# Attention pipeline: new unit order in ORDER, a twelve-deep probability buffer, and shifted places for weighing, copying and normalising

A Trainium2 kernel in raw Bass, reviewed for correctness before it was run.

## The reference

~~~python
import numpy as np
import jax
import jax.numpy as jnp
def _softmax(x, axis=-1):
    return jax.nn.softmax(x, axis=axis)
def _gelu(x):
    return jax.nn.gelu(x, approximate=True)
def _silu(x):
    return jax.nn.silu(x)
def _sigmoid(x):
    return jax.nn.sigmoid(x)
def _layernorm(x, axis=-1, eps=1e-05):
    m = jnp.mean(x, axis=axis, keepdims=True)
    v = jnp.var(x, axis=axis, keepdims=True)
    return (x - m) / jnp.sqrt(v + eps)
def _scatter_add(tgt, idx, src, axis=0):
    return tgt.at[idx].add(src)
def _segment_sum(src, seg, n):
    return jax.ops.segment_sum(src, seg, n)
kernel_name = 'mk_macaron_d1_jaxref_r8_9ff5e4'
def setup_inputs(seed: int=0):
    np.random.seed(seed)
    _w = jnp.asarray
    def _L0_attn_setup():
        import jax, jax.numpy as jnp
        import numpy as np
        import math
        D_MODEL = 128
        N_HEADS = 16
        HEAD_DIM = D_MODEL // N_HEADS
        LAMBDA_INIT = 0.8 - 0.6 * math.exp(-0.3 * 0)
        EPS = 1e-06
        def _rope_cache(seq_len, head_dim, dtype):
            half = head_dim // 2
            inv_freq = 1.0 / 10000.0 ** (jnp.arange(half, dtype=jnp.float32) / max(half, 1))
            ang = jnp.arange(seq_len, dtype=jnp.float32)[:, None] * inv_freq[None, :]
            return (jnp.cos(ang).astype(dtype)[None, None], jnp.sin(ang).astype(dtype)[None, None])
        def _apply_rope(x, cos, sin):
            half = x.shape[-1] // 2
            x1, x2 = (x[..., :half], x[..., half:])
            return jnp.concatenate([x1 * cos - x2 * sin, x1 * sin + x2 * cos], axis=-1)
        key = jax.random.key(seed)
        ks = jax.random.split(key, 16)
        B, S, D = (2, 256, D_MODEL)
        s = 0.02
        return {'x': jax.random.normal(ks[0], (B, S, D), jnp.float32), 'Wq': jax.random.normal(ks[1], (2 * D, D), jnp.float32) * s, 'bq': jnp.zeros((2 * D,), jnp.float32), 'Wk': jax.random.normal(ks[2], (2 * D, D), jnp.float32) * s, 'bk': jnp.zeros((2 * D,), jnp.float32), 'Wv': jax.random.normal(ks[3], (D, D), jnp.float32) * s, 'bv': jnp.zeros((D,), jnp.float32), 'Wo': jax.random.normal(ks[4], (D, D), jnp.float32) * s, 'bo': jnp.zeros((D,), jnp.float32), 'head_norm_w': jnp.ones((N_HEADS, HEAD_DIM), jnp.float32), 'lq1': jax.random.normal(ks[5], (N_HEADS, HEAD_DIM), jnp.float32) * 0.1, 'lk1': jax.random.normal(ks[6], (N_HEADS, HEAD_DIM), jnp.float32) * 0.1, 'lq2': jax.random.normal(ks[7], (N_HEADS, HEAD_DIM), jnp.float32) * 0.1, 'lk2': jax.random.normal(ks[8], (N_HEADS, HEAD_DIM), jnp.float32) * 0.1}
    _L0_attn_in = _L0_attn_setup()
    def _L0_ffn_setup():
        import jax, jax.numpy as jnp
        import numpy as np
        DIM = 128
        NUM_EXPERTS = 8
        ACTIVE_EXPERTS = 2
        EXPERT_DIM = 256
        key = jax.random.key(seed)
        k1, k2, k3, k4 = jax.random.split(key, 4)
        x = jax.random.normal(k1, (1, 256, DIM), dtype=jnp.float32)
        gate_w = jax.random.normal(k2, (NUM_EXPERTS, DIM), dtype=jnp.float32) * 0.02
        balance_bias = jnp.zeros((NUM_EXPERTS,), dtype=jnp.float32)
        w1 = jax.random.normal(k3, (NUM_EXPERTS, EXPERT_DIM, DIM), dtype=jnp.float32) * 0.02
        w2 = jax.random.normal(k4, (NUM_EXPERTS, DIM, EXPERT_DIM), dtype=jnp.float32) * 0.02
        return {'x': x, 'gate_w': gate_w, 'balance_bias': balance_bias, 'w1': w1, 'w2': w2}
    _L0_ffn_in = _L0_ffn_setup()
    _d = {'L0_attn_x': _L0_attn_in['x'], 'L0_attn_Wq': _L0_attn_in['Wq'], 'L0_attn_bq': _L0_attn_in['bq'], 'L0_attn_Wk': _L0_attn_in['Wk'], 'L0_attn_bk': _L0_attn_in['bk'], 'L0_attn_Wv': _L0_attn_in['Wv'], 'L0_attn_bv': _L0_attn_in['bv'], 'L0_attn_Wo': _L0_attn_in['Wo'], 'L0_attn_bo': _L0_attn_in['bo'], 'L0_attn_head_norm_w': _L0_attn_in['head_norm_w'], 'L0_attn_lq1': _L0_attn_in['lq1'], 'L0_attn_lk1': _L0_attn_in['lk1'], 'L0_attn_lq2': _L0_attn_in['lq2'], 'L0_attn_lk2': _L0_attn_in['lk2'], 'L0_ffn_gate_w': _L0_ffn_in['gate_w'], 'L0_ffn_balance_bias': _L0_ffn_in['balance_bias'], 'L0_ffn_w1': _L0_ffn_in['w1'], 'L0_ffn_w2': _L0_ffn_in['w2']}
    _x0 = _d['L0_attn_x']
    _d['L0_attn_x'] = jax.random.normal(jax.random.fold_in(jax.random.key(seed), 1), (32, 256, 128), dtype=_x0.dtype)
    del _x0
    return _d
def reference(L0_attn_x, L0_attn_Wq, L0_attn_bq, L0_attn_Wk, L0_attn_bk, L0_attn_Wv, L0_attn_bv, L0_attn_Wo, L0_attn_bo, L0_attn_head_norm_w, L0_attn_lq1, L0_attn_lk1, L0_attn_lq2, L0_attn_lk2, L0_ffn_gate_w, L0_ffn_balance_bias, L0_ffn_w1, L0_ffn_w2):
    def _L0_attn_ref(x, Wq, bq, Wk, bk, Wv, bv, Wo, bo, head_norm_w, lq1, lk1, lq2, lk2):
        import jax, jax.numpy as jnp
        import numpy as np
        import math
        D_MODEL = 128
        N_HEADS = 16
        HEAD_DIM = D_MODEL // N_HEADS
        LAMBDA_INIT = 0.8 - 0.6 * math.exp(-0.3 * 0)
        EPS = 1e-06
        def _rope_cache(seq_len, head_dim, dtype):
            half = head_dim // 2
            inv_freq = 1.0 / 10000.0 ** (jnp.arange(half, dtype=jnp.float32) / max(half, 1))
            ang = jnp.arange(seq_len, dtype=jnp.float32)[:, None] * inv_freq[None, :]
            return (jnp.cos(ang).astype(dtype)[None, None], jnp.sin(ang).astype(dtype)[None, None])
        def _apply_rope(x, cos, sin):
            half = x.shape[-1] // 2
            x1, x2 = (x[..., :half], x[..., half:])
            return jnp.concatenate([x1 * cos - x2 * sin, x1 * sin + x2 * cos], axis=-1)
        B, S, D = x.shape
        H, hd = (N_HEADS, HEAD_DIM)
        dtype = x.dtype
        q = (x @ Wq.T + bq).reshape(B, S, H, 2 * hd).transpose(0, 2, 1, 3)
        k = (x @ Wk.T + bk).reshape(B, S, H, 2 * hd).transpose(0, 2, 1, 3)
        v = (x @ Wv.T + bv).reshape(B, S, H, hd).transpose(0, 2, 1, 3)
        q1, q2 = (q[..., :hd], q[..., hd:])
        k1, k2 = (k[..., :hd], k[..., hd:])
        cos, sin = _rope_cache(S, hd, dtype)
        q1, q2 = (_apply_rope(q1, cos, sin), _apply_rope(q2, cos, sin))
        k1, k2 = (_apply_rope(k1, cos, sin), _apply_rope(k2, cos, sin))
        scale = 1.0 / math.sqrt(hd)
        s1 = jnp.einsum('bhqd,bhkd->bhqk', q1, k1) * scale
        s2 = jnp.einsum('bhqd,bhkd->bhqk', q2, k2) * scale
        causal = jnp.triu(jnp.ones((S, S), bool), k=1)
        neg = jnp.finfo(dtype).min
        s1 = jnp.where(causal, neg, s1)
        s2 = jnp.where(causal, neg, s2)
        a1 = jax.nn.softmax(s1, axis=-1)
        a2 = jax.nn.softmax(s2, axis=-1)
        lam = LAMBDA_INIT + jnp.exp(jnp.sum(lq1 * lk1, -1)) - jnp.exp(jnp.sum(lq2 * lk2, -1))
        attn = a1 - lam.astype(dtype)[None, :, None, None] * a2
        out = jnp.einsum('bhqk,bhkd->bhqd', attn, v)
        rms = jnp.mean(out * out, axis=-1, keepdims=True)
        out = out * jax.lax.rsqrt(rms + EPS)
        out = out * head_norm_w[None, :, None, :]
        out = out * (1.0 - LAMBDA_INIT)
        out = out.transpose(0, 2, 1, 3).reshape(B, S, D)
        return out @ Wo.T + bo
    def _L0_ffn_ref(x, gate_w, balance_bias, w1, w2):
        import jax, jax.numpy as jnp
        import numpy as np
        DIM = 128
        NUM_EXPERTS = 8
        ACTIVE_EXPERTS = 2
        EXPERT_DIM = 256
        B, S, D = x.shape
        T = B * S
        xf = x.reshape(T, D)
        gate_logits = jnp.einsum('td,ed->te', xf, gate_w)
        gate_scores = jax.nn.sigmoid(gate_logits + balance_bias)
        topk_scores, topk_idx = jax.lax.top_k(gate_scores, ACTIVE_EXPERTS)
        topk_scores = topk_scores / (topk_scores.sum(axis=-1, keepdims=True) + 1e-06)
        comb = jnp.zeros((T, NUM_EXPERTS), dtype=x.dtype)
        comb = comb.at[jnp.arange(T)[:, None], topk_idx].add(topk_scores)
        h = jax.nn.silu(jnp.einsum('td,ehd->teh', xf, w1))
        expert_out = jnp.einsum('teh,edh->ted', h, w2)
        out = jnp.einsum('te,ted->td', comb, expert_out)
        return out.reshape(B, S, D)
    x = L0_attn_x
    x = x + 0.5 * _L0_ffn_ref(_layernorm(x, axis=-1), L0_ffn_gate_w, L0_ffn_balance_bias, L0_ffn_w1, L0_ffn_w2)
    x = x + _L0_attn_ref(_layernorm(x, axis=-1), L0_attn_Wq, L0_attn_bq, L0_attn_Wk, L0_attn_bk, L0_attn_Wv, L0_attn_bv, L0_attn_Wo, L0_attn_bo, L0_attn_head_norm_w, L0_attn_lq1, L0_attn_lk1, L0_attn_lq2, L0_attn_lk2)
    x = x + 0.5 * _L0_ffn_ref(_layernorm(x, axis=-1), L0_ffn_gate_w, L0_ffn_balance_bias, L0_ffn_w1, L0_ffn_w2)
    return x
_drawn_inputs = setup_inputs
def setup_inputs(seed=0):
    import zlib
    import numpy as np
    out = dict(_drawn_inputs(seed))
    spreads = {'L0_attn_bq': (0.0, 0.8),
     'L0_attn_bk': (0.0, 0.8),
     'L0_attn_bv': (0.0, 0.1),
     'L0_attn_bo': (0.0, 0.1),
     'L0_attn_head_norm_w': (1.0, 0.2),
     'L0_ffn_balance_bias': (0.0, 2.0)}
    factors = {'L0_attn_Wq': 8.0,
     'L0_attn_Wk': 8.0,
     'L0_attn_lq1': 8.0,
     'L0_attn_lk1': 8.0,
     'L0_attn_lq2': 8.0,
     'L0_attn_lk2': 8.0,
     'L0_ffn_gate_w': 25.721}
    for name, (base, spread) in spreads.items():
        noise = np.random.default_rng([zlib.crc32(name.encode()), seed]).standard_normal(out[name].shape)
        drawn = base * np.exp(spread * noise) if base else spread * noise
        out[name] = jnp.asarray(drawn.astype(out[name].dtype))
    for name, factor in factors.items():
        out[name] = (out[name] * factor).astype(out[name].dtype)
    return out
~~~

## The kernel before

This version passed the check below.

Parts that the change does not touch are left out, as marked.

~~~python
import math
from contextlib import ExitStack
import numpy as np
import concourse.bass as bass
from concourse import mybir
F32 = mybir.dt.float32
BF16 = mybir.dt.bfloat16
U32 = mybir.dt.uint32
ALU = mybir.AluOpType
ACT = mybir.ActivationFunctionType
AX = mybir.AxisListType
P = 128
D = 128
B, S = 32, 256
T = B * S
H, HD = 16, 8
HS = 2 * H
LAMBDA_INIT = 0.8 - 0.6 * math.exp(-0.3 * 0)
RMS_EPS = 1e-6
LN_EPS = 1e-5
SCALE = 1.0 / math.sqrt(HD)
E, EH = 8, 256
MASKED = -1e30
# ... lines 24 to 30 left out
FT = 512
FB = T // FT
FTT = FT // P
HC = E * EH // P
NHT = 8
NUP = 4
NYW = 4
def ffn(nc, tag, x_in, x_out, w):
    with ExitStack() as ctx:
        def sb(name, shape, dt=F32):
            return ctx.enter_context(nc.sbuf_tensor(f"{tag}_{name}", shape, dt))
        def ps(name, shape, dt=F32):
            return ctx.enter_context(nc.psum_tensor(f"{tag}_{name}", shape, dt))
        def sem(name):
            return ctx.enter_context(nc.semaphore(f"{tag}_{name}"))
# ... lines 46 to 99 left out
        LN, GATE = 3, 16
# ... lines 101 to 247 left out
                            wait(dve, comb_ready, at(r, c, 1, 1))
                        nc.vector.tensor_tensor(yw[:, e % NYW], y[:, e % 2],
                                                comb[:, c % 2, :, e:e + 1].to_broadcast([P, FTT, D]),
                                                ALU.mult).then_inc(weighted, 1)
                        if more and e == 0:
                            ln_stats(r, c + 1)
                        if more and e == 1:
                            normalise(r, c + 1)
                        if more and e == 4:
                            logits(r, c + 1)
                        if more and e == 7:
                            gate(r, c + 1)
                blocks(dve, body)
            @block.tensor
            def _(pe):
                def transpose_x(r, c):
                    wait(pe, xn_ready, at(r, c, 1, 1))
                    wait(pe, xt_ready, at(r, c))
                    for t in range(FTT):
                        last = nc.tensor.transpose(xt_ps[:, t * P:(t + 1) * P], xn[:, t], ident[:])
                    last.then_inc(transposed, 1)
                def gate_logits(r, c):
                    wait(pe, xt_ready, at(r, c, 1, 1))
                    wait(pe, z_ready, at(r, c))
                    for t in range(FTT):
                        last = nc.tensor.matmul(gate_ps[:, t], xt[:, c % 2, t * P:(t + 1) * P], gate_w[:],
                                                start=True, stop=True)
                    last.then_inc(logits_done, 1)
                pe.wait_ge(const_step, 3)
                pe.wait_ge(weights_in, 64)
                transpose_x(0, 0)
                gate_logits(0, 0)
                def down(r, c, e):
                    wait(pe, hidden_ready, at(r, c, HC, 2 * e + 2))
                    wait(pe, weighted, at(r, c, E, e - 1))
                    for t in range(FTT):
                        for k in (2 * e, 2 * e + 1):
                            last = nc.tensor.matmul(y[:, e % 2, t], ht[:, k % NHT, t * P:(t + 1) * P], w2[:, k],
                                                    start=(k % 2 == 0), stop=(k % 2 == 1))
                    last.then_inc(expert_done, 1)
                def body(r, c, more):
                    for e in range(E):
                        for k in (2 * e, 2 * e + 1):
                            wait(pe, hidden_ready, at(r, c, HC, k - NUP + 1))
                            nc.tensor.matmul(up[:, k % NUP], w1[:, k * P:(k + 1) * P], xt[:, c % 2],
                                             start=True, stop=True).then_inc(up_done, 1)
                        if e:
                            down(r, c, e - 1)
                        if more and e == 3:
                            transpose_x(r, c + 1)
                        if more and e == 5:
                            gate_logits(r, c + 1)
                    down(r, c, E - 1)
                blocks(pe, body)
NSLOT = 3
NP = 6
TERMS = ((0, 0), (0, 1), (0, 2), (1, 0), (1, 1), (2, 0))
ROWS = len(TERMS) * HD
AUG = 52
QB = S // P
NC4 = 4
VW = 32
ORDER = [("XT", 0), ("S", 0), ("T", 6), ("QK", 0), ("S", 1), ("T", 7), ("QK", 1), ("S", 2), ("T", 8), ("S", 3), ("T", 9),
         ("OT", 0), ("S", 4), ("T", 10), ("OP", 0), ("S", 5), ("T", 11), ("V", 0), ("S", 6), ("T", 0), ("S", 7), ("T", 1),
         ("S", 8), ("NT", 0), ("T", 2), ("S", 9), ("NT", 1), ("T", 3), ("S", 10), ("T", 4), ("S", 11), ("T", 5), ("NM", 0)]
UNITS = {"XT": 1, "QK": 2, "V": 1, "S": 12, "T": 12, "NT": 2, "OT": 1, "OP": 1, "NM": 1}
def offset(kind, u):
    if kind == "T":
        return -1 if u < 6 else -2
    return {"XT": 1, "QK": 1, "V": 1, "S": 0, "NM": 0, "NT": -2, "OT": -3, "OP": -3}[kind]
class Turn:
    def __init__(self, r, c, looped):
        self.r, self.c, self.looped = r, c, looped
    def runs(self, off):
        return self.looped or 0 <= self.c + off < B
    def at(self, off, per=1, add=0):
        return self.r * (3 * per) + ((self.c + off) * per + add)
    def slot(self, off):
        return (self.c + off) % NSLOT
    def uses(self, off, per=1):
        return self.r * per + ((self.c + off) // NSLOT + 1) * per
def turns(engine, body, first):
    start = 4
    for i in range(first, start):
        body(Turn(0, i, False))
    n = (B - 2 - start) // NSLOT
    with engine.Fori(0, n) as r:
        for k in range(NSLOT):
            body(Turn(r, start + k, True))
    for i in range(start + NSLOT * n, B + 3):
        body(Turn(0, i, False))
def attention(nc, tag, x_in, x_out, w):
    stack_q = nc.dram_tensor(f"{tag}_stack_q", (NSLOT, 2, AUG, H, S), BF16).ap()
    stack_k = nc.dram_tensor(f"{tag}_stack_k", (NSLOT, 2, AUG, H, S), BF16).ap()
    max_rows = nc.dram_tensor(f"{tag}_max_rows", (NSLOT, 2 * 3 * H, S), BF16).ap()
    with ExitStack() as ctx:
        def sb(name, shape, dt=F32):
            return ctx.enter_context(nc.sbuf_tensor(f"{tag}_{name}", shape, dt))
        def ps(name, shape, dt=F32):
            return ctx.enter_context(nc.psum_tensor(f"{tag}_{name}", shape, dt))
        def sem(name):
            return ctx.enter_context(nc.semaphore(f"{tag}_{name}"))
        wqk = sb("wqk", [P, 2 * NC4, P])
        bqk = sb("bqk", [P, 2 * NC4])
        wv = sb("wv", [P, D])
        bv = sb("bv", [P, D])
        wo = sb("wo", [P, D])
        bo = sb("bo", [P, D])
        rope = sb("rope", [P, 2, S])
        norm_w = sb("norm_w", [P, D])
        lam_in = sb("lam_in", [P, 4, D])
        lam_prod = sb("lam_prod", [P, 2, D])
        lam_sum = sb("lam_sum", [P, 2, H])
        lam_exp = sb("lam_exp", [P, 2, H])
        stream_w = sb("stream_w", [P, H, 2])
        ident = sb("ident", [P, P])
        ident16 = sb("ident16", [P, P], BF16)
        mask = sb("mask", [P, 2, P], BF16)
        one_rows = sb("one_rows", [16, 3, H * S // 16], BF16)
        zero_rows = sb("zero_rows", [16, 4, H * S // 16], BF16)
# ... lines 368 to 388 left out
        nmax_t = sb("nmax_t", [2 * 3 * H, S], BF16)
        prob = sb("prob", [P, NP, 1024])
        o_t = sb("o_t", [P, 4, 2, S])
        rsum = sb("rsum", [P, QB, HS])
# ... lines 393 to 440 left out
        NORM = 11
        def wait_unit(engine, turn, kind, n):
            wait(engine, pe[kind], turn.at(offset(kind, n), UNITS[kind], n + 1))
        with nc.Block() as block:
            @block.sync
            def _(sp):
# ... lines 447 to 466 left out
                def body(turn):
                    if turn.runs(2) and not (turn.c == -2 and not turn.looped):
                        load_x(turn)
                    if turn.runs(-3):
                        wait_apart(sp, read["OP"], turn.at(-4, 1, 1))
                        sp.dma_start(xr[:, turn.slot(-3)], x_in[bass.ds(turn.at(-3, S), S), :]
                                     .rearrange("(t p) d -> p t d", p=P)).then_inc(xr_in[turn.slot(-3)], 16)
                    if turn.runs(1):
                        k = turn.slot(1)
                        for n, dst in ((0, stack_q), (1, stack_k)):
# ... lines 477 to 484 left out
                        for s in range(2):
                            sp.dma_start(kd[s * AUG:(s + 1) * AUG, k, :, s, :], stack_k[k, s]).then_inc(stack_in[k], 16)
                    if turn.runs(-3):
                        wait_apart(sp, read["OP"], turn.at(-3, 1, 1))
                        wait_apart(sp, stored, turn.at(-3, 16))
                        sp.dma_start(x_out[bass.ds(turn.at(-3, S), S), :].rearrange("(t p) d -> p t d", p=P),
                                     xo[:, turn.slot(-3)]).then_inc(stored, 16)
                    if turn.runs(0):
                        k = turn.slot(0)
                        wait_apart(sp, read["NM"], turn.at(0, 1, 1))
                        sp.dma_start(max_rows[k], nmax_t[:]).then_inc(max_out, 16)
                        wait_apart(sp, max_out, turn.at(0, 16, 16))
# ... lines 497 to 502 left out
            def _(pool):
# ... lines 504 to 508 left out
                                        base=0, pattern=[[-1, P]], channel_multiplier=1)
                nc.gpsimd.affine_select(out=mask[:], in_=mask[:], compare_op=ALU.is_ge, fill=MASKED,
                                        base=0, pattern=[[0, 2], [-1, P]], channel_multiplier=1).then_inc(setup, 1)
                def ln_rstd(turn):
                    wait(pool, ln_step, turn.at(2, 3, 3))
                    nc.gpsimd.tensor_tensor(rstd[:], var_eps[:], minus_half[:], ALU.pow).then_inc(rstd_ready, 1)
                def low_part(turn, n, what):
                    if not turn.runs(1):
                        return
                    if what == "sum":
                        wait(pool, read["QK"], turn.at(1, 2, n + 1))
                        wait(pool, left_step, turn.at(0, 4, n + 1))
                        nc.gpsimd.tensor_tensor(qk[:, n], turned[:, n, 0], turned[:, n, 1], ALU.add).then_inc(qk_ready, 1)
                    elif what == "less high":
                        wait(pool, hi_ready, turn.at(1, 2, n + 1))
                        nc.gpsimd.tensor_tensor(left[:, n], qk[:, n], parts[:, n, 0], ALU.subtract).then_inc(left_step, 1)
                    else:
                        wait(pool, mid_ready, turn.at(1, 2, n + 1))
                        nc.gpsimd.tensor_tensor(parts[:, n, 2], left[:, n], parts[:, n, 1],
                                                ALU.subtract).then_inc(left_step, 1)
                def causal(turn, u):
                    wait_apart(pool, prob_ready, turn.at(offset("T", u), 12, u + 1))
                    p = prob[:, u % NP]
                    p = p.rearrange("k (a q) -> k a q", q=P) if u % 3 == 2 else \
                        p.rearrange("k (a q) -> k a q", q=S)[:, :, 0:P]
                    nc.gpsimd.affine_select(out=p, in_=p, compare_op=ALU.is_ge, fill=0.0, base=0,
                                            pattern=[[0, p.shape[1]], [1, P]], channel_multiplier=-1).then_inc(masked, 1)
                def streams(turn):
                    wait(pool, norm_step, turn.at(-2, NORM, 6))
                    ow = o_w[:].rearrange("p b (h s) d -> p (b h) s d", s=2)
                    of = o[:].rearrange("p b h d -> p (b h) d")
                    nc.gpsimd.tensor_tensor(of, ow[:, :, 0], ow[:, :, 1], ALU.add).then_inc(pool_norm, 1)
                    wait(pool, pool_norm, turn.at(-2, 5, 1))
                    of = o[:].rearrange("p b h d -> p (b h d)")
                    nc.gpsimd.tensor_tensor(o_sq[:].rearrange("p b h d -> p (b h d)"), of, of, ALU.mult).then_inc(pool_norm, 1)
                def scaled(turn):
                    wait(pool, norm_step, turn.at(-3, NORM, NORM))
                    nc.gpsimd.tensor_tensor(o_n[:].rearrange("p b h d -> p (b h) d"), o[:].rearrange("p b h d -> p (b h) d"),
                                            rrms[:].unsqueeze(2).to_broadcast([P, QB * H, HD]), ALU.mult).then_inc(pool_norm, 1)
                    wait(pool, pool_norm, turn.at(-3, 5, 3))
                    wait(pool, pe["OT"], turn.at(-4, 1, 1))
                    nc.gpsimd.tensor_tensor(o_f[:], o_n[:].rearrange("p b h d -> p b (h d)"),
                                            norm_w[:].unsqueeze(1).to_broadcast([P, QB, D]), ALU.mult).then_inc(pool_norm, 1)
                    wait(pool, xr_in[turn.slot(-3)], turn.uses(-3, 16))
                    wait(pool, read["OP"], turn.at(-4, 1, 1))
                    nc.gpsimd.tensor_tensor(xrb[:], xr[:, turn.slot(-3)], bo[:].unsqueeze(1).to_broadcast([P, QB, D]),
                                            ALU.add).then_inc(pool_norm, 1)
                pool.wait_ge(dve_setup, 6)
                pool.wait_ge(weights_in, 16 * 12)
                def body(turn):
                    for kind, u in ORDER:
                        if kind == "T" and turn.runs(offset(kind, u)):
                            causal(turn, u)
                        if kind == "T" and u >= 6:
                            low_part(turn, u % 2, ("sum", "less high", "low")[u // 2 - 3])
                        if (kind, u) == ("T", 7) and turn.runs(-3):
                            scaled(turn)
                        if (kind, u) == ("T", 3) and turn.runs(-2):
                            streams(turn)
                        if (kind, u) == ("S", 8) and turn.runs(2):
                            ln_rstd(turn)
                ln_rstd(Turn(0, -2, False))
                turns(pool, body, -1)
            @block.scalar
            def _(act):
                act.wait_ge(dve_setup, 3)
                nc.scalar.activation(ln_ms[:], y0[:], ACT.Ln).then_inc(lam_ready, 1)
                act.wait_ge(lam_sums, 1)
                nc.scalar.activation(lam_exp[:], lam_sum[:], ACT.Exp).then_inc(lam_ready, 1)
                def body(turn):
                    for kind, u in ORDER:
                        if kind == "XT" and turn.runs(1):
                            wait_unit(act, turn, kind, u)
                            wait(act, pe["V"], turn.at(0, 1, 1))
                            nc.scalar.activation(xt[:], ring[:, 0, 0:S], ACT.Copy).then_inc(read["XT"], 1)
                        if kind == "T" and turn.runs(offset(kind, u)):
                            wait_unit(act, turn, kind, u)
                            wait(act, pv_done, turn.at(offset(kind, u), 4, (u - NP) // 3 + 1))
                            nc.scalar.activation(prob[:, u % NP], ring[:, ORDER.index((kind, u)) % 3], ACT.Exp,
                                                 scale=SCALE).then_inc(prob_ready, 1)
                        if (kind, u) in (("T", 7), ("T", 8)) and turn.runs(1):
                            n = u - 7
                            wait(act, qk_ready, turn.at(1, 2, n + 1))
                            wait(act, stack_out, turn.at(0, 16 * 2 * len(TERMS), 16 * 2 * len(TERMS)))
                            nc.scalar.activation(parts[:, n, 0], qk[:, n], ACT.Copy).then_inc(hi_ready, 1)
                        if (kind, u) in (("T", 9), ("T", 10)) and turn.runs(1):
                            n = u - 9
                            wait(act, left_step, turn.at(1, 4, n + 1))
                            nc.scalar.activation(parts[:, n, 1], left[:, n], ACT.Copy).then_inc(mid_ready, 1)
                        if (kind, u) == ("T", 4) and turn.runs(-1):
                            o_copy(turn, -1, 0)
                        if (kind, u) in (("T", 7), ("T", 10), ("T", 1)) and turn.runs(-2):
                            o_copy(turn, -2, {7: 1, 10: 2, 1: 3}[u])
                        if (kind, u) == ("T", 6) and turn.runs(-3):
                            wait(act, norm_step, turn.at(-3, NORM, 7))
                            nc.scalar.activation(ln_ms[:], ms_eps[:], ACT.Ln).then_inc(rms_step, 1)
                            wait(act, rms_step, turn.at(-3, 2, 1))
                            nc.scalar.activation(y0[:], ln_ms[:], ACT.Exp, scale=-0.5).then_inc(rms_step, 1)
                        if kind == "OT" and turn.runs(-3):
                            wait_unit(act, turn, kind, u)
                            wait(act, pe["OP"], turn.at(-4, 1, 1))
                            nc.scalar.activation(of_t[:], ring[:, ORDER.index((kind, u)) % 3, 0:S],
                                                 ACT.Copy).then_inc(read["OT"], 1)
                        if kind == "NM" and turn.runs(0):
                            wait_unit(act, turn, kind, u)
                            wait(act, max_out, turn.at(-1, 16, 16))
                            nc.scalar.activation(nmax_t[:], ring[0:2 * 3 * H, ORDER.index((kind, u)) % 3, 0:S // 2]
                                                 .bitcast(BF16), ACT.Copy).then_inc(read["NM"], 1)
                def o_copy(turn, off, g):
                    wait(act, pv_done, turn.at(off, 4, g + 1))
                    wait(act, pe["NT"], turn.at(off - 1, 2, 2))
                    nc.scalar.activation(o_t[:, g], o_ps[:, g % 2], ACT.Copy).then_inc(o_copied, 1)
                turns(act, body, -1)
            @block.vector
            def _(dve):
                nc.vector.memset(one_rows[:], 1.0).then_inc(dve_setup, 1)
                nc.vector.memset(zero_rows[:], 0.0).then_inc(dve_setup, 1)
                nc.vector.memset(y0[:], 1.0).then_inc(dve_setup, 1)
                nc.vector.memset(v[:], 0.0).then_inc(dve_setup, 1)
                nc.vector.memset(kd[:].bitcast(U32), 0).then_inc(dve_setup, 1)
                dve.wait_ge(dve_setup, 4)
                nc.vector.memset(v[:, :, :, :, HD:HD + 1], 1.0).then_inc(dve_setup, 1)
                dve.wait_ge(setup, 2)
                nc.vector.tensor_copy(ident16[:], ident[:]).then_inc(dve_setup, 1)
                dve.wait_ge(weights_in, 16 * 12)
                for n in range(2):
                    last = nc.vector.tensor_tensor(lam_prod[:, n], lam_in[:, 2 * n], lam_in[:, 2 * n + 1], ALU.mult)
                last.then_inc(lam_step, 1)
                dve.wait_ge(lam_step, 1)
                nc.vector.tensor_reduce(lam_sum[:], lam_prod[:].rearrange("p n (h d) -> p n h d", d=HD), AX.X,
                                        ALU.add).then_inc(lam_sums, 1)
                nc.vector.memset(stream_w[:, :, 0], 1.0)
                nc.vector.tensor_scalar(norm_w[:], norm_w[:], 1.0 - LAMBDA_INIT, None, ALU.mult).then_inc(lam_step, 1)
                dve.wait_ge(lam_ready, 2)
                nc.vector.scalar_tensor_tensor(out=stream_w[:, :, 1], in0=lam_exp[:, 1], scalar=-LAMBDA_INIT,
                                               in1=lam_exp[:, 0], op0=ALU.add, op1=ALU.subtract).then_inc(lam_step, 1)
                dve.wait_ge(lam_step, 3)
                def ln_stats(turn):
                    wait(dve, x_in_s[turn.slot(2)], turn.uses(2, 16))
                    for t in range(QB):
                        last = nc.vector.bn_stats(stats[:, t], x[:, turn.slot(2), t])
                    last.then_inc(ln_step, 1)
                    wait_apart(dve, ln_step, turn.at(2, 3, 1))
                    for t in range(QB):
                        last = nc.vector.bn_aggr(mean_var[:, t], stats[:, t])
                    last.then_inc(ln_step, 1)
                    wait(dve, ln_step, turn.at(2, 3, 2))
                    nc.vector.tensor_scalar(var_eps[:], mean_var[:, :, 1], LN_EPS, None, ALU.add).then_inc(ln_step, 1)
# ... lines 657 to 663 left out
                def body(turn):
# ... lines 665 to 667 left out
                    for pos, (kind, u) in enumerate(ORDER):
                        if not turn.runs(offset(kind, u)):
                            pass
                        elif kind == "QK":
# ... lines 672 to 690 left out
                        elif kind == "S":
# ... lines 692 to 696 left out
                            nc.vector.tensor_reduce(nmax[:, b, n:n + cnt], ring[:, pos % 3]
                                                    .rearrange("p (a k) -> p a k", k=width), AX.X, ALU.max,
                                                    negate=True).then_inc(read["S"], 1)
                        elif kind == "NT":
                            wait_unit(dve, turn, kind, u)
                            got = ring[:, pos % 3].rearrange("p (a c) -> p a c", c=VW)
# ... lines 703 to 706 left out
                            nc.vector.tensor_tensor(o_w[:, u], got[:, :, 0:HD],
                                                    rsum_w[:, u].unsqueeze(2).to_broadcast([P, HS, HD]),
                                                    ALU.mult).then_inc(norm_step, 1)
                        elif kind == "OP":
                            wait_unit(dve, turn, kind, u)
                            wait(dve, pool_norm, turn.at(-3, 5, 5))
                            wait(dve, stored, turn.at(-4, 16, 16))
                            nc.vector.tensor_tensor(xo[:, turn.slot(-3)], ring[:, pos % 3, 0:S]
                                                    .rearrange("p (t d) -> p t d", d=D), xrb[:], ALU.add).then_inc(read["OP"], 1)
                        if (kind, u) == ("XT", 0) and turn.runs(-3):
                            wait(dve, pool_norm, turn.at(-3, 5, 2))
                            nc.vector.tensor_reduce(ms[:], o_sq[:].rearrange("p b h d -> p (b h) d"), AX.X,
                                                    ALU.add).then_inc(ms_ready, 1)
                            wait(dve, ms_ready, turn.at(-3, 1, 1))
                            nc.vector.tensor_scalar(ms_eps[:], ms[:], 1.0 / HD, RMS_EPS, ALU.mult,
                                                    ALU.add).then_inc(norm_step, 1)
                        if (kind, u) == ("S", 1) and turn.runs(-3):
                            wait(dve, rms_step, turn.at(-3, 2, 2))
                            norm(nc.vector.tensor_tensor(newton[:], ms_eps[:], y0[:], ALU.mult), -3, 8)
                            norm(nc.vector.tensor_tensor(newton2[:], newton[:], y0[:], ALU.mult), -3, 9)
                            norm(nc.vector.tensor_scalar(newton[:], newton2[:], -0.5, 1.5, ALU.mult, ALU.add), -3, 10)
                            nc.vector.tensor_tensor(rrms[:], newton[:], y0[:], ALU.mult).then_inc(norm_step, 1)
                        if (kind, u) == ("S", 7) and turn.runs(2):
                            ln_stats(turn)
                        if (kind, u) == ("S", 10) and turn.runs(2):
                            normalise(turn)
                        if (kind, u) == ("S", 11) and turn.runs(0):
                            def part(instruction, n):
                                instruction.then_inc(max_step, 1)
# ... lines 736 to 740 left out
                            wait(dve, read["S"], turn.at(0, 12, 12))
                            wait(dve, pe["NM"], turn.at(-1, 1, 1))
                            part(nc.vector.tensor_copy(rows(0), flat(nmax)), 1)
                            part(nc.vector.tensor_tensor(flat(nmax_left), flat(nmax), rows(0), ALU.subtract), 2)
# ... lines 745 to 751 left out
            def _(te):
                te.wait_ge(dve_setup, 7)
                te.wait_ge(weights_in, 16 * 12)
                def free(turn, pos):
                    back = pos - 3
                    c = turn.c
                    while True:
# ... lines 759 to 763 left out
                        before = Turn(turn.r, c, turn.looped)
                        if before.runs(offset(kind, u)):
                            break
                        back -= 3
                    if kind == "T":
                        wait(te, prob_ready, before.at(offset(kind, u), 12, u + 1))
                    elif kind == "NT":
                        wait(te, norm_step, before.at(offset(kind, u), NORM, 3 * u + 3))
                    else:
                        wait(te, read[kind], before.at(offset(kind, u), UNITS[kind], u + 1))
                def mm(out, lhs, rhs, start=True, stop=True):
                    return nc.tensor.matmul(out, lhs, rhs, start=start, stop=stop)
                def weigh(turn, off, g):
                    wait(te, masked, turn.at(off, 12, 3 * g + 3))
                    wait(te, o_copied, turn.at(off, 4, g - 1))
                    k = turn.slot(off)
                    for j in range(2):
                        for b in range(2):
                            for i in range(4):
                                h = (8 * g + 4 * j + i) // 2
                                p = prob[:, (3 * g + j) % NP, i * S:(i + 1) * S] if b == 0 else \
                                    prob[:, (3 * g + 2) % NP, (4 * j + i) * P:(4 * j + i + 1) * P]
                                last = nc.tensor.matmul(o_ps[VW * i:VW * (i + 1), g % 2, j, b * P:S], v[:, k, b, h], p,
                                                        start=(b == 0), stop=(b == 1), tile_position=(0, VW * i))
                    last.then_inc(pv_done, 1)
                def body(turn):
                    for pos, (kind, u) in enumerate(ORDER):
                        buf = ring[:, pos % 3]
                        if turn.runs(offset(kind, u)):
                            free(turn, pos)
                            if kind == "XT":
                                wait(te, xn_ready, turn.at(1, 1, 1))
                                for t in range(QB):
                                    last = nc.tensor.transpose(buf[:, t * P:(t + 1) * P], xn[:, t], ident[:])
                            elif kind == "QK":
                                wait(te, read["XT"], turn.at(1, 1, 1))
                                for n in range(4):
                                    last = mm(buf[:, n * S:(n + 1) * S], wqk[:, 4 * u + n], xt[:])
                            elif kind == "V":
                                for t in range(QB):
                                    last = mm(buf[:, t * D:(t + 1) * D], xt[:, t * P:(t + 1) * P], wv[:])
                            elif kind == "S":
                                k = turn.slot(0)
                                if u == 0:
                                    wait(te, stack_in[k], turn.uses(0, 48))
                                b, h0, width = (0, 4 * u, P) if u < 4 else (1, 2 * (u - 4), S)
                                for n in range(1024 // (2 * width)):
                                    out = buf[:, n * 2 * width:(n + 1) * 2 * width].rearrange("q (s k) -> q s k", s=2)
                                    mm(out, qs[:, k, h0 + n, b * P:(b + 1) * P], kd[:, k, h0 + n, :, 0:width], stop=False)
                                    last = mm(out[:, :, b * P:(b + 1) * P], ident16[:], mask[:], start=False)
                            elif kind == "T":
                                k = turn.slot(offset(kind, u))
                                if u == 0:
                                    wait(te, max_in, turn.at(-1, 32, 32))
                                g, n = divmod(u, 3)
                                for i in range(8 if n == 2 else 4):
                                    hs = 8 * g + (i if n == 2 else 4 * n + i)
                                    b = 1 if n == 2 else 0
                                    q0 = b * P
                                    last = mm(buf[:, i * (S - q0):(i + 1) * (S - q0)],
                                              kd[:, k, hs // 2, hs % 2, b * P:(b + 1) * P], qs[:, k, hs // 2, q0:S])
                            elif kind == "NT":
                                wait(te, o_copied, turn.at(-2, 4, 4))
                                for n in range(8):
                                    last = nc.tensor.transpose(buf[:, n * P:(n + 1) * P],
                                                               o_t[:, n // 2, n % 2, u * P:(u + 1) * P], ident[:])
                            elif kind == "OT":
                                wait(te, pool_norm, turn.at(-3, 5, 4))
                                for t in range(QB):
                                    last = nc.tensor.transpose(buf[:, t * P:(t + 1) * P], o_f[:, t], ident[:])
                            elif kind == "OP":
                                wait(te, read["OT"], turn.at(-3, 1, 1))
                                for t in range(QB):
                                    last = mm(buf[:, t * D:(t + 1) * D], of_t[:, t * P:(t + 1) * P], wo[:])
                            elif kind == "NM":
                                wait(te, max_step, turn.at(0, 4, 4))
                                for b in range(QB):
                                    last = nc.tensor.transpose(
                                        buf[0:2 * 3 * H, b * P // 2:(b + 1) * P // 2].bitcast(BF16),
                                        nmax_parts[:, b].rearrange("p s r h -> p (s r h)"), ident16[:])
                            last.then_inc(pe[kind], 1)
                        if (kind, u) == ("T", 3) and turn.runs(-1):
                            weigh(turn, -1, 0)
                        if (kind, u) in (("T", 6), ("T", 9), ("T", 0)) and turn.runs(-2):
                            weigh(turn, -2, {6: 1, 9: 2, 0: 3}[u])
                turns(te, body, -1)
def layout(L0_attn_x, L0_attn_Wq, L0_attn_bq, L0_attn_Wk, L0_attn_bk, L0_attn_Wv, L0_attn_bv, L0_attn_Wo, L0_attn_bo,
           L0_attn_head_norm_w, L0_attn_lq1, L0_attn_lk1, L0_attn_lq2, L0_attn_lk2, L0_ffn_gate_w,
           L0_ffn_balance_bias, L0_ffn_w1, L0_ffn_w2):
    c = np.ascontiguousarray
    order = np.array([[[[(2 * pp + ch) * 2 * HD + s * HD + d for pp in range(H // 2)] for d in range(HD)]
                       for s in range(2)] for ch in range(2)]).reshape(2, P)
    partner = np.where(order % HD < HD // 2, order + HD // 2, order - HD // 2)
    rows = np.stack([order, partner])
    wqk = np.stack([L0_attn_Wq[rows], L0_attn_Wk[rows]])
    bqk = np.stack([L0_attn_bq[rows], L0_attn_bk[rows]])
    half = HD // 2
    freq = np.float32(1.0) / np.power(np.float32(10000.0), np.arange(half, dtype=np.float32) / np.float32(half))
    angle = (np.arange(S, dtype=np.float32)[None, :] * freq[:, None]).astype(np.float64)
    d = order[0] % HD
    cos = np.cos(angle)[d % half]
    sin = np.sin(angle)[d % half] * np.where(d < half, -1.0, 1.0)[:, None]
    return {
        "x": c(L0_attn_x.reshape(T, D)),
        "gate_w": c(L0_ffn_gate_w.T),
        "gate_b": c(L0_ffn_balance_bias),
        "w1": c(L0_ffn_w1.reshape(E * EH, D).T),
        "w2": c(L0_ffn_w2.transpose(0, 2, 1).reshape(HC, P, D).transpose(1, 0, 2)),
        "wqk": c(wqk.reshape(2 * NC4, P, D).transpose(2, 0, 1)),
        "bqk": c(bqk.reshape(2 * NC4, P).T),
        "wv": c(L0_attn_Wv.T),
        "wo": c(L0_attn_Wo.T),
        "bv": c(L0_attn_bv),
        "bo": c(L0_attn_bo),
        "norm_w": c(L0_attn_head_norm_w.reshape(D)),
        "lq1": c(L0_attn_lq1.reshape(D)), "lk1": c(L0_attn_lk1.reshape(D)),
        "lq2": c(L0_attn_lq2.reshape(D)), "lk2": c(L0_attn_lk2.reshape(D)),
        "rope": c(np.stack([cos, sin], 1).astype(np.float32)),
    }
def build(nc, a, out):
    x1 = nc.dram_tensor("x1", (T, D), F32).ap()
    x2 = nc.dram_tensor("x2", (T, D), F32).ap()
    ffn(nc, "ffn1", a["x"], x1, a)
    attention(nc, "att", x1, x2, a)
    ffn(nc, "ffn2", x2, out, a)
def kernel(**inputs):
    import numpy as _np
    import concourse.bacc as _bacc
    from concourse.bass_utils import run_bass_kernel_spmd as _run
    arrays = layout(**{k: _np.asarray(v) for k, v in inputs.items()})
    nc = _bacc.Bacc("TRN2", target_bir_lowering=False, num_devices=1)
    aps = {n: nc.dram_tensor(n, a.shape, mybir.dt.from_np(a.dtype), kind="ExternalInput").ap()
           for n, a in arrays.items()}
    out = nc.dram_tensor("out", (T, D), F32, kind="ExternalOutput").ap()
    build(nc, aps, out)
    r = _run(nc, [arrays], core_ids=[0])
    return r.results[0]["out"].reshape(B, S, D)
~~~

## The change

The change gives the attention pipeline more slack between the exp on the Scalar engine, the causal masking on GpSimd and the weighing matmuls on the Tensor engine. `prob` grows to one slot per T unit of a batch, and weighing groups 0 to 2 and their copies run about one unit later. NT moves forward in the turn and OT and OP move back, so the normalising chain has longer to finish. V also moves earlier, and the last weighing group follows S6 so that its result is copied before NT.

~~~diff
--- before.py
+++ after.py
@@ -299,18 +299,19 @@
                             gate_logits(r, c + 1)
                     down(r, c, E - 1)
                 blocks(pe, body)
 NSLOT = 3
-NP = 6
+NP = 12
 TERMS = ((0, 0), (0, 1), (0, 2), (1, 0), (1, 1), (2, 0))
 ROWS = len(TERMS) * HD
 AUG = 52
 QB = S // P
 NC4 = 4
 VW = 32
 ORDER = [("XT", 0), ("S", 0), ("T", 6), ("QK", 0), ("S", 1), ("T", 7), ("QK", 1), ("S", 2), ("T", 8), ("S", 3), ("T", 9),
-         ("OT", 0), ("S", 4), ("T", 10), ("OP", 0), ("S", 5), ("T", 11), ("V", 0), ("S", 6), ("T", 0), ("S", 7), ("T", 1),
-         ("S", 8), ("NT", 0), ("T", 2), ("S", 9), ("NT", 1), ("T", 3), ("S", 10), ("T", 4), ("S", 11), ("T", 5), ("NM", 0)]
+         ("S", 4), ("T", 10), ("V", 0), ("S", 5), ("T", 11), ("S", 6), ("T", 0), ("S", 7), ("NT", 0), ("T", 1),
+         ("S", 8), ("NT", 1), ("T", 2), ("OT", 0), ("S", 9), ("T", 3), ("OP", 0), ("S", 10), ("T", 4), ("S", 11), ("T", 5),
+         ("NM", 0)]
 UNITS = {"XT": 1, "QK": 2, "V": 1, "S": 12, "T": 12, "NT": 2, "OT": 1, "OP": 1, "NM": 1}
 def offset(kind, u):
     if kind == "T":
         return -1 if u < 6 else -2
@@ -560,11 +561,11 @@
                         if kind == "T" and turn.runs(offset(kind, u)):
                             causal(turn, u)
                         if kind == "T" and u >= 6:
                             low_part(turn, u % 2, ("sum", "less high", "low")[u // 2 - 3])
-                        if (kind, u) == ("T", 7) and turn.runs(-3):
+                        if (kind, u) == ("T", 0) and turn.runs(-3):
                             scaled(turn)
-                        if (kind, u) == ("T", 3) and turn.runs(-2):
+                        if (kind, u) == ("T", 4) and turn.runs(-2):
                             streams(turn)
                         if (kind, u) == ("S", 8) and turn.runs(2):
                             ln_rstd(turn)
                 ln_rstd(Turn(0, -2, False))
@@ -594,12 +595,12 @@
                         if (kind, u) in (("T", 9), ("T", 10)) and turn.runs(1):
                             n = u - 9
                             wait(act, left_step, turn.at(1, 4, n + 1))
                             nc.scalar.activation(parts[:, n, 1], left[:, n], ACT.Copy).then_inc(mid_ready, 1)
-                        if (kind, u) == ("T", 4) and turn.runs(-1):
+                        if (kind, u) == ("T", 5) and turn.runs(-1):
                             o_copy(turn, -1, 0)
-                        if (kind, u) in (("T", 7), ("T", 10), ("T", 1)) and turn.runs(-2):
-                            o_copy(turn, -2, {7: 1, 10: 2, 1: 3}[u])
+                        if (kind, u) in (("T", 8), ("T", 11), ("T", 0)) and turn.runs(-2):
+                            o_copy(turn, -2, {8: 1, 11: 2, 0: 3}[u])
                         if (kind, u) == ("T", 6) and turn.runs(-3):
                             wait(act, norm_step, turn.at(-3, NORM, 7))
                             nc.scalar.activation(ln_ms[:], ms_eps[:], ACT.Ln).then_inc(rms_step, 1)
                             wait(act, rms_step, turn.at(-3, 2, 1))
@@ -841,12 +842,12 @@
                                     last = nc.tensor.transpose(
                                         buf[0:2 * 3 * H, b * P // 2:(b + 1) * P // 2].bitcast(BF16),
                                         nmax_parts[:, b].rearrange("p s r h -> p (s r h)"), ident16[:])
                             last.then_inc(pe[kind], 1)
-                        if (kind, u) == ("T", 3) and turn.runs(-1):
+                        if (kind, u) == ("T", 4) and turn.runs(-1):
                             weigh(turn, -1, 0)
-                        if (kind, u) in (("T", 6), ("T", 9), ("T", 0)) and turn.runs(-2):
-                            weigh(turn, -2, {6: 1, 9: 2, 0: 3}[u])
+                        if (kind, u) in (("T", 7), ("T", 10), ("S", 6)) and turn.runs(-2):
+                            weigh(turn, -2, {7: 1, 10: 2, 6: 3}[u])
                 turns(te, body, -1)
 def layout(L0_attn_x, L0_attn_Wq, L0_attn_bq, L0_attn_Wk, L0_attn_bk, L0_attn_Wv, L0_attn_bv, L0_attn_Wo, L0_attn_bo,
            L0_attn_head_norm_w, L0_attn_lq1, L0_attn_lk1, L0_attn_lq2, L0_attn_lk2, L0_ffn_gate_w,
            L0_ffn_balance_bias, L0_ffn_w1, L0_ffn_w2):
~~~

## The check

The check is the build for the chip, then a run in the instruction-level simulator with its race detector on. The run must end, and the outputs must be finite and agree with the reference within bounds. The ways it can end:

A. it passes
B. a data race: two accesses to the same memory (SBUF, PSUM or DRAM) that nothing orders, a PSUM bank conflict among them
C. a semaphore race: a wait that different increments can meet, or an increment or clear that is not ordered with a wait and can change what the wait sees
D. deadlock or hang: instructions wait on each other for ever, whether the build finds the cycle, the simulator stops, or the run times out
E. NaN or inf turns up in an output or on the way
F. wrong values: finite, but they differ from the reference by more than the check allows
G. a read of memory that was never written or still holds another tile's data, or an access out of bounds
H. the build refuses the kernel: no space, an operand or instruction that the hardware rules do not allow, or a check of the builder such as low-precision accumulation
I. the chip stops the program with an error

## The review, before the run

Some of the Vector and Tensor code is elided. Where a wait is inferred, the reason is given.

**Ring slots.** The new ORDER still has 33 entries, so `pos % 3` stays aligned from turn to turn. Readers use `pos` or `ORDER.index(...)`, and the hard-coded `ring[:, 0, 0:S]` for XT is still position 0. The positions that matter are T10 12, V 13, S5 14, T11 15, S6 16, T0 17, NT0 19, NT1 22, OT 24 and OP 27.

**V, the `v` slots and the last weighing group (least trusted).** V works for batch c+1 and fills `v` slot (c+1)%3. `weigh(turn, -2, g)` reads `k = turn.slot(off)`, which is (c-2)%3, the same slot. Groups 1 to 3 of batch c-2 are weighed in this very turn, so the Vector write of V must wait for group 3, `pv_done` at 4(c-2)+4.

That wait is in elided lines, but the earlier version needs it. There V sat at 17 and group 3 ran after T0 at 19, so an unguarded write would overwrite a live operand. The copy `o_copied` for group 3 cannot have been the guard, because it came after T1 at 21, behind S7 at 20, which itself needs V read.

In the old order V used ring slot 2, and the next user of that slot was S7 at 20. Group 3 was issued after 19, before the Tensor engine had to wait for `read["V"]`.

In the new order V at 13 uses ring slot 1, and the next user is S6 at 16. `free(turn, 16)` steps back to 13, finds V, and waits on `read[kind]`, the `read["V"]` count for batch c+1. Group 3 is now issued under `("S", 6)`, after the S6 matmuls in program order.

In turn 2:
- The Tensor engine has issued group 0 in turn 1 and groups 1 and 2 after T7 and T10, so `pv_done` is 3.
- It issues V for batch 3, then S5 and T11, and stops at S6 until `read["V"]` reaches 4.
- The Vector engine is at V for batch 3, before S5, and needs `pv_done` >= 4 to overwrite slot 0, which still holds batch 0.
- The fourth increment comes only from group 3, behind S6.

Scalar then stops at T0 and GpSimd at its mask, since neither can get T0 from the Tensor engine. Turns 0 and 1 escape, because the required counts there are -4 and 0. Had group 3 been issued under T11, ahead of S6, the circle would be open.

**`prob`.** With NP = 12 each unit has its own slot. The guard `(u - NP) // 3 + 1` gives 4c + u//3 - 3, exactly the previous batch's group u//3. Safe.

**`o_ps`.** Group g waits for `o_copied` at g-1. Copies at T5, T8, T11 and T0 follow weighing after T4, T7, T10 and S6, and NT0 at 19 follows the last copy. Taken alone this is consistent.

**`pool_norm`.** `scaled` at T0 still precedes `streams` at T4, so the order 3, 4, 5 and then the next batch's 1, 2 is kept. `o` is safe because `scaled` waits for count 3 before it goes on. `o_w` and `o_sq` stay guarded by the Vector wait for count 2 and by norm step 6.

**OT and OP.** OT at 24 follows `scaled` at T0. OP at 27 waits for `read["OT"]`. The store and the next `xrb` write keep their `read["OP"]` waits. Safe.

**`norm_step`.** The Vector order 7, 8–11, then the next batch's 1–6 is unchanged. NT0 and NT1 share ring slot 1, and `free` waits for norm step 3 between them.

**SBUF.** `prob` grows from 24 to 48 KiB per partition. Visible and inferred shapes come to about 200 KiB: `kd` 48, `qs` 24, `v` 12, `turned`/`qk`/`left`/`parts` 22, constants 17, the rest small. The Trainium skill's page "SBUF — State Buffer" gives about 208 KiB usable. It probably fits, without much room.

**Numerics, shapes and PSUM footprint.** These do not change.

A 2%, B 3%, C 1%, D 88%, E 0%, F 1%, G 1%, H 4%, I 0%.

Forecast: D

## The result

The version deadlocked.

~~~text
DeadlockException: Deadlock detected!
simulate(): machine quiescent with 20 timeline(s) still parked — deadlock:
  core 0 I-2630: parked on SemWait { wait: SyncWait { sync_type: semaphore, id: 161, ant_name: Some("att_NM_read"), wait_mode: sem_ge_imm, wait_value: Some(3), wait_reg: None }, receive_overhead_ns: 0 }
  core 0 I-3183: parked on SemWait { wait: SyncWait { sync_type: semaphore, id: 168, ant_name: Some("att_prob_ready"), wait_mode: sem_ge_imm, wait_value: Some(13), wait_reg: None }, receive_overhead_ns: 8 }
  core 0 I-4034: parked on SemWait { wait: SyncWait { sync_type: semaphore, id: 148, ant_name: Some("att_T_computed"), wait_mode: sem_ge_imm, wait_value: Some(13), wait_reg: None }, receive_overhead_ns: 4 }
  core 0 I-5108: parked on SemWait { wait: SyncWait { sync_type: semaphore, id: 169, ant_name: Some("att_pv_done"), wait_mode: sem_ge_imm, wait_value: Some(4), wait_reg: None }, receive_overhead_ns: 7 }
  core 0 I-5109: parked on DeviceAcquire { device: Engine { engine: DVE, component: WAIT_STAGE }, role: OTHER, parts: DeviceParts { mask: 65535, mode: 0 } }
  core 0 I-5111: parked on DeviceAcquire { device: Engine { engine: DVE, component: WAIT_STAGE }, role: OTHER, parts: DeviceParts { mask: 65535, mode: 0 } }
  core 0 I-5113: parked on DeviceAcquire { device: Engine { engine: DVE, component: WAIT_STAGE }, role: OTHER, parts: DeviceParts { mask: 65535, mode: 0 } }
  core 0 I-5115: parked on DeviceAcquire { device: Engine { engine: DVE, component: WAIT_STAGE }, role: OTHER, parts: DeviceParts { mask: 65535, mode: 0 } }
  core 0 I-5117: parked on DeviceAcquire { device: Engine { engine: DVE, component: WAIT_STAGE }, role: OTHER, parts: DeviceParts { mask: 65535, mode: 0 } }
  core 0 I-5118: parked on DeviceAcquire { device: Engine { engine: DVE, component: WAIT_STAGE }, role: OTHER, parts: DeviceParts { mask: 65535, mode: 0 } }
  core 0 I-5120: parked on DeviceAcquire { device: Engine { engine: DVE, component: WAIT_STAGE }, role: OTHER, parts: DeviceParts { mask: 65535, mode: 0 } }
  core 0 I-6596: parked on DeviceAcquire { device: Engine { engine: PE, component: WAIT_STAGE }, role: OTHER, parts: DeviceParts { mask: 65535, mode: 0 } }
  core 0 I-6596: parked on SemWait { wait: SyncWait { sync_type: semaphore, id: 155, ant_name: Some("att_V_read"), wait_mode: sem_ge_imm, wait_value: Some(4), wait_reg: None }, receive_overhead_ns: 29 }
  core 0 I-6597: parked on DeviceAcquire { device: Engine { engine: PE, component: WAIT_STAGE }, role: OTHER, parts: DeviceParts { mask: 65535, mode: 0 } }
[cut]
~~~

## The repair

A later version passed the same check. Against the failing version:

~~~diff
--- before.py
+++ after.py
@@ -302,19 +302,19 @@
 NSLOT = 3
 NP = 12
 TERMS = ((0, 0), (0, 1), (0, 2), (1, 0), (1, 1), (2, 0))
 ROWS = len(TERMS) * HD
 AUG = 52
 QB = S // P
 NC4 = 4
 VW = 32
 ORDER = [("XT", 0), ("S", 0), ("T", 6), ("QK", 0), ("S", 1), ("T", 7), ("QK", 1), ("S", 2), ("T", 8), ("S", 3), ("T", 9),
-         ("S", 4), ("T", 10), ("V", 0), ("S", 5), ("T", 11), ("S", 6), ("T", 0), ("S", 7), ("NT", 0), ("T", 1),
+         ("S", 4), ("T", 10), ("S", 5), ("T", 11), ("S", 6), ("T", 0), ("V", 0), ("S", 7), ("NT", 0), ("T", 1),
          ("S", 8), ("NT", 1), ("T", 2), ("OT", 0), ("S", 9), ("T", 3), ("OP", 0), ("S", 10), ("T", 4), ("S", 11), ("T", 5),
          ("NM", 0)]
 UNITS = {"XT": 1, "QK": 2, "V": 1, "S": 12, "T": 12, "NT": 2, "OT": 1, "OP": 1, "NM": 1}
 def offset(kind, u):
     if kind == "T":
         return -1 if u < 6 else -2
     return {"XT": 1, "QK": 1, "V": 1, "S": 0, "NM": 0, "NT": -2, "OT": -3, "OP": -3}[kind]
 class Turn:
     def __init__(self, r, c, looped):
~~~

## Why

**The lines.** Two placements from the change cause the hang together. The first is `("T", 10), ("V", 0), ("S", 5), ("T", 11), ("S", 6)`, which puts V at position 13, in ring slot 1. The second is `weigh(turn, -2, {7: 1, 10: 2, 6: 3}[u])` under `("S", 6)`, which puts weighing group 3 after the S6 matmuls at position 16, also ring slot 1.

**Code order, Tensor engine.** V (13), S5 (14), T11 (15), the wait in `free` for S6, the S6 matmuls (16), then group 3. For position 16, `free` steps back to 13, finds V and waits on `read["V"]`.

**Code order, Vector engine.** V comes first and S5 after it. V fills `v` slot (c+1)%3. Group 3 of batch c-2 reads slot (c-2)%3, which is the same slot, so V must wait for that group.

**The numbers, turn c = 2:**
- `read["V"]` for batch 3 is `at(1, 1, 1)` = 4. The message has `att_V_read` at 4, next to entries for the PE wait stage.
- `pv_done` for batch 0 complete is `at(-2, 4, 4)` = 4. The message has `att_pv_done` at 4, followed by instructions queued in the DVE wait stage.
- The Scalar engine waits for T0 of batch 1: 12 + 1 = 13, which is `att_T_computed` at 13.
- GpSimd waits for the exp of the same unit, `att_prob_ready` at 13.
- The Sync engine waits for NM of batch 2, `att_NM_read` at 3.

Groups 0, 1 and 2 have raised `pv_done` to 3. The Scalar engine, parked at T0, is already past `o_copy` for group 2, which itself waits for 3.

Group 3's own waits are met. It needs `masked` at 12, and GpSimd has moved past T11 to the 13th unit. It needs `o_copied` at 2, and the copies of groups 0 and 1 lie behind the Scalar engine. Only its place behind S6 holds it back.

The Vector engine, at V, waits for the fourth `pv_done`. The Tensor engine holds that increment behind S6, and S6 waits for the Vector engine's V read. Earlier turns escape because the same formula gives 0 in turn 1 and negative values before it.

**Why the old order passed.** V stood at 17 in ring slot 2, and group 3 was issued after T0 at 19. The next user of slot 2 was S7 at 20, so group 3 was issued before the Tensor engine had to wait for V's read.

**The repair.** It changes one thing: V moves behind T0, to position 17. S6 moves to 15, and its `free` now steps back to T10 at 12 and waits on `prob_ready`. Group 3, still under `("S", 6)`, is issued before V. The next user of V's ring slot 2 is T1 at 20, after group 3, so in the same turn no wait on `read["V"]` stands in front of group 3.

This is a cure and does not silence the check. No wait was dropped, and the overwrite of the `v` slot is still ordered after its last reader.

**Lines not involved.** `NP = 12`, the shifted `scaled`, `streams` and `o_copy`, the groups under T7, T10 and T4, and the new places of OT, OP and NT all remain in the version that passed. The `("S", 6)` placement remains too. It was harmful here because V stood ahead of it and S6 took V's ring slot.

**Not settled.** The Vector engine's `pv_done` wait is in lines left out, so its exact text is inferred from the message. Keeping V at 13 and issuing group 3 directly under T11 should also open the circle: not run.

## On a chip

It would hang on a chip as well: the Trainium skill's "TensorE: Matmul & The Clock Gate" says matmuls stay in program order, so group 3 cannot pass S6, and "Debugging Trainium Hangs" lists an unsatisfiable set of semaphore waits as a cause of kernel hangs, seen as an execution timeout. That the kernel would stop this way rests on those pages and the code; no chip run is shown.

## The review in hindsight

The review was right in letter, place and turn. The step that decided it was computing the ring slot of the moved unit: "`free(turn, 16)` steps back to 13, finds V, and waits on `read[kind]`", set against group 3 being "issued under `("S", 6)`, after the S6 matmuls in program order".

The Vector engine's wait was not visible. The review derived it from the shared slot, (c+1)%3 = (c-2)%3, and from the old order, where V also came before group 3 and so needed such a guard. The message confirms the value 4 for both `att_pv_done` and `att_V_read`, and the stops of Scalar and GpSimd at T0.

It could have added that group 3's own waits, `masked` at 12 and `o_copied` at 2, were already met. That leaves its place in program order as the only obstacle. Its reserve about SBUF space is answered by the repaired version, which keeps `NP = 12` and passes. Its remark on issuing group 3 under T11 remains not run.

## What to carry to other kernels

When units of a software pipeline are reordered over a rotating buffer, recompute for every moved unit its slot and which later unit must wait for that slot to be read. Then list, on the producing engine, what stands behind that wait: if the reader itself needs an increment from there before it can free the slot, the two wait for each other for ever. Do the count for the first turn in which the required value exceeds what earlier groups have given, since start-up turns with zero or negative thresholds run through. On one in-order engine, work that releases a buffer must be issued before the first wait that depends on that buffer's next writer.
